# A change to a kernel

A Trainium2 kernel in Tile. Each change is traced through the code before it is run; then its result is given, and at the end why.

## The inputs

From the reference program:

~~~python
kernel_name = 'mk_seq_postln_d1_jaxref_r4_a7640d'
_drawn_inputs = setup_inputs
def setup_inputs(seed: int=0):
    np.random.seed(seed)
    _w = jnp.asarray
    def _L0_attn_setup():
        import jax, jax.numpy as jnp
        import numpy as np
        B, S, D, H = (2, 512, 512, 16)
        HD = D // H
        key = jax.random.key(seed)
        kx, kq, kk, kv, ko = jax.random.split(key, 5)
        scale = 1.0 / np.sqrt(D)
        return {'x': jax.random.normal(kx, (B, S, D), dtype=jnp.float32), 'wq': jax.random.normal(kq, (D, D), dtype=jnp.float32) * scale, 'wk': jax.random.normal(kk, (D, D), dtype=jnp.float32) * scale, 'wv': jax.random.normal(kv, (D, D), dtype=jnp.float32) * scale, 'wo': jax.random.normal(ko, (D, D), dtype=jnp.float32) * scale}
    _L0_attn_in = _L0_attn_setup()
    def _L0_ffn_setup():
        import jax, jax.numpy as jnp
        import numpy as np
        RANK = 64
        SCALING = 1.0 / RANK
        TEMPERATURE = 1.0
        key = jax.random.key(seed)
        k_x, k_a, k_b, k_w = jax.random.split(key, 4)
        B_, S, D = (4, 512, 512)
        E, R, O = (8, RANK, 512)
        x = jax.random.normal(k_x, (B_, S, D), dtype=jnp.float32)
        A = jax.random.normal(k_a, (E, R, D), dtype=jnp.float32) * (1.0 / np.sqrt(D))
        Bw = jax.random.normal(k_b, (E, O, R), dtype=jnp.float32) * 0.02
        Wr = jax.random.normal(k_w, (E, D), dtype=jnp.float32) * (1.0 / np.sqrt(D))
        br = jnp.zeros((E,), dtype=jnp.float32)
        return {'x': x, 'A': A, 'B': Bw, 'Wr': Wr, 'br': br}
    _L0_ffn_in = _L0_ffn_setup()
    _d = {'L0_attn_x': _L0_attn_in['x'], 'L0_attn_wq': _L0_attn_in['wq'], 'L0_attn_wk': _L0_attn_in['wk'], 'L0_attn_wv': _L0_attn_in['wv'], 'L0_attn_wo': _L0_attn_in['wo'], 'L0_ffn_A': _L0_ffn_in['A'], 'L0_ffn_B': _L0_ffn_in['B'], 'L0_ffn_Wr': _L0_ffn_in['Wr'], 'L0_ffn_br': _L0_ffn_in['br']}
    _x0 = _d['L0_attn_x']
    _d['L0_attn_x'] = jax.random.normal(jax.random.fold_in(jax.random.key(seed), 1), (4, 1024, 512), dtype=_x0.dtype)
    del _x0
    return _d
def setup_inputs(seed=0):
    import zlib
    import numpy as np
    out = dict(_drawn_inputs(seed))
    spreads = {'L0_ffn_br': (0.0, 0.8)}
    factors = {'L0_ffn_A': 8.0, 'L0_ffn_B': 8.0, 'L0_ffn_Wr': 8.0}
    for name, (base, spread) in spreads.items():
        noise = np.random.default_rng([zlib.crc32(name.encode()), seed]).standard_normal(out[name].shape)
        drawn = base * np.exp(spread * noise) if base else spread * noise
        out[name] = jnp.asarray(drawn.astype(out[name].dtype))
    for name, factor in factors.items():
        out[name] = (out[name] * factor).astype(out[name].dtype)
    return out
~~~

## The kernel

This version passes the check below.

~~~python
from contextlib import ExitStack
import concourse.bass as bass
import concourse.tile as tile
from concourse import mybir
from concourse.bass import ts
from concourse.masks import make_identity
from concourse._compat import with_exitstack
F32 = mybir.dt.float32
AF = mybir.ActivationFunctionType
ALU = mybir.AluOpType
AX = mybir.AxisListType
PSUM = bass.MemoryType.PSUM
P = 128
HD = 32
GH = P // HD
TB = 512
EPS = 1e-5
def spread(*lists):
    placed = [((i + 0.5) / len(w), n, f) for n, w in enumerate(lists) for i, f in enumerate(w)]
    return [f for _, _, f in sorted(placed, key=lambda x: x[:2])]
@with_exitstack
def attention_then_experts(
    ctx: ExitStack,
    tc: tile.TileContext,
    x: bass.AP,
    xt: bass.AP,
    wq: bass.AP,
    wk: bass.AP,
    wv: bass.AP,
    wo: bass.AP,
    wa: bass.AP,
    wb: bass.AP,
    wr: bass.AP,
    br: bass.AP,
    out: bass.AP,
    rank: int,
):
    nc = tc.nc
    B, S, D = x.shape
    E = wr.shape[1]
    C = D // P
    NK = S // P
    NB = S // TB
    NT = TB // P
    assert E * rank == D and P % rank == 0
    scaling = 1.0 / rank
    const = ctx.enter_context(tc.tile_pool(name="const", bufs=1))
    p1 = ctx.enter_context(tc.tile_pool(name="p1", bufs=1))
    p2 = ctx.enter_context(tc.tile_pool(name="p2", bufs=2))
    ps_s = ctx.enter_context(tc.tile_pool(name="ps_s", bufs=2, space=PSUM))
    ps_o = ctx.enter_context(tc.tile_pool(name="ps_o", bufs=1, space=PSUM))
    ps_m = ctx.enter_context(tc.tile_pool(name="ps_m", bufs=3, space=PSUM))
    def weight(name, src, eng):
        w = const.tile([P, C, src.shape[1]], F32, tag=name, name=name)
        eng.dma_start(w, src.rearrange("(c p) o -> p c o", p=P))
        return w
    def load_xt(b):
        t = p1.tile([P, C, S], F32, tag="xT", name=f"xT_{b}")
        src = xt[b].rearrange("(c p) s -> p c s", p=P)
        for n in range(NB):
            eng = (nc.sync, nc.scalar)[n % 2] if b == 0 else nc.sync
            eng.dma_start(t[:, :, ts(n, TB)], src[:, :, ts(n, TB)])
        return t
    wq_sb = weight("wq", wq, nc.sync)
    wk_sb = weight("wk", wk, nc.scalar)
    xT = {0: load_xt(0)}
    wv_sb = weight("wv", wv, nc.gpsimd)
    wo_sb = weight("wo", wo, nc.sync)
    wr_sb = weight("wr", wr, nc.gpsimd)
    wa_sb = weight("wa", wa, nc.sync)
    wb_sb = weight("wb", wb, nc.gpsimd)
    br_sb = const.tile([P, E], F32, tag="br", name="br_sb")
    nc.gpsimd.dma_start(br_sb, br.to_broadcast((P, E)))
    ident = const.tile([P, P], F32, tag="ident", name="ident")
    make_identity(nc, ident)
    eps = const.tile([P, 1], F32, tag="eps", name="eps")
    nc.gpsimd.memset(eps, EPS)
    rev = const.tile([P, NT, E], F32, tag="rev", name="rev")
    for e in range(E):
        nc.gpsimd.memset(rev[:, :, e], float(E - e))
    expand = const.tile([E, D], F32, tag="expand", name="expand")
    nc.gpsimd.memset(expand, 1.0)
    nc.gpsimd.affine_select(
        out=expand, in_=expand, compare_op=ALU.is_ge, fill=0.0, base=0, pattern=[[1, D]], channel_multiplier=-rank
    )
    nc.gpsimd.affine_select(
        out=expand, in_=expand, compare_op=ALU.is_ge, fill=0.0, base=rank - 1, pattern=[[-1, D]], channel_multiplier=rank
    )
    units = [(b, g) for b in range(B) for g in range(C)]
    qT, kT, vS, aT = {}, {}, {}, {}
    def project_qk(b, g):
        q_t = p2.tile([P, S], F32, tag="qT", name=f"qT_{b}_{g}")
        k_t = p2.tile([P, S], F32, tag="kT", name=f"kT_{b}_{g}")
        qT[b, g], kT[b, g] = q_t, k_t
        def block(dst, w, n, copy):
            def f():
                ps = ps_m.tile([P, TB], F32, tag="m", name="ps_qk")
                for c in range(C):
                    nc.tensor.matmul(
                        ps, w[:, c, ts(g, P)], xT[b][:, c, ts(n, TB)], start=(c == 0), stop=(c == C - 1)
                    )
                copy(dst[:, ts(n, TB)], ps)
            return f
        return [
            block(dst, w, n, copy)
            for n in range(NB)
            for dst, w, copy in ((q_t, wq_sb, nc.scalar.copy), (k_t, wk_sb, nc.vector.tensor_copy))
        ]
    def project_v(b):
        v_t = p2.tile([P, NK, D], F32, tag="v", name=f"v_{b}")
        vS[b] = v_t
        def row(t):
            def f():
                ps = ps_m.tile([P, TB], F32, tag="m", name="ps_v")
                for c in range(C):
                    nc.tensor.matmul(
                        ps[:, :D], xT[b][:, c, ts(t, P)], wv_sb[:, c, :], start=(c == 0), stop=(c == C - 1)
                    )
                nc.scalar.copy(v_t[:, t, :], ps[:, :D])
            return f
        return [row(t) for t in range(NK)]
    def before(u):
        if u == len(units):
            return []
        b, g = units[u]
        work = project_qk(b, g) + (project_v(b) if g == 0 else [])
        if g == C - 1 and b + 1 < B:
            work.insert(2 * NB, lambda: xT.update({b + 1: load_xt(b + 1)}))
        return work
    def attend(u):
        b, g = units[u]
        den = p2.tile([P, NK, GH], F32, tag="dn", name=f"den_{b}_{g}")
        acc, weights = {}, {}
        def softmax(t, heads):
            rows = [slice(j * HD, (j + 1) * HD) for j in heads]
            tiles = [ps_s.tile([P, NB, TB], F32, tag="s", name="ps_s") for _ in heads]
            for n in range(NB):
                for ps, r in zip(tiles, rows):
                    nc.tensor.matmul(ps[:, n, :], qT[b, g][r, ts(t, P)], kT[b, g][r, ts(n, TB)], start=True, stop=True)
            probs = []
            for ps, j in zip(tiles, heads):
                neg = p2.tile([P, 1], F32, tag="neg", name="neg", bufs=4)
                nc.vector.tensor_reduce(neg, ps, axis=AX.XY, op=ALU.max, negate=True)
                pr = p2.tile([P, NK, P], F32, tag="p", name="probs", bufs=3)
                nc.scalar.activation(
                    pr.rearrange("p k q -> p (k q)"),
                    ps.rearrange("p n q -> p (n q)"),
                    AF.Exp,
                    bias=neg,
                    accum_out=den[:, t, j : j + 1],
                )
                probs.append(pr)
            return probs
        def turn(t, heads, probs):
            for j, pr in zip(heads, probs):
                w = p2.tile([P, NK, P], F32, tag="w", name="weights", bufs=5)
                for i in range(2):
                    ps = ps_m.tile([P, NK // 2, P], F32, tag="m", name="ps_w")
                    for k in range(NK // 2):
                        nc.tensor.transpose(ps[:, k, :], pr[:, i * (NK // 2) + k, :], ident)
                    copy = nc.vector.tensor_copy if i else nc.scalar.copy
                    copy(w[:, ts(i, NK // 2), :], ps)
                weights[t, j] = w
        def combine(t):
            n = t // NT
            if t % NT == 0:
                acc[n] = ps_o.tile([P, NT, P], F32, tag="o", name="ps_acc")
            for k in range(NK):
                for j in range(GH):
                    nc.tensor.matmul(
                        acc[n][j * HD : (j + 1) * HD, t % NT, :],
                        vS[b][:, k, g * P + j * HD : g * P + (j + 1) * HD],
                        weights[t, j][:, k, :],
                        start=(k == 0),
                        stop=(k == NK - 1),
                    )
            if t % NT == NT - 1:
                divide(n)
        def divide(n):
            rec = p2.tile([P, NT, GH], F32, tag="rec", name="rec")
            nc.vector.reciprocal(rec, den[:, ts(n, NT), :])
            wide = p1.tile([P, NT, GH, HD], F32, tag="recT", name="wide")
            nc.gpsimd.tensor_copy(wide, rec.unsqueeze(3).to_broadcast((P, NT, GH, HD)))
            ps = ps_m.tile([P, NT, P], F32, tag="m", name="ps_rec")
            for i in range(NT):
                nc.tensor.transpose(ps[:, i, :], wide[:, i, :, :].rearrange("p h d -> p (h d)"), ident)
            recT = p1.tile([P, NT, P], F32, tag="recT", name="recT")
            nc.scalar.copy(recT, ps)
            if n == 0:
                aT[b, g] = p2.tile([P, S], F32, tag="aT", name=f"aT_{b}_{g}", bufs=5)
            nc.vector.tensor_mul(aT[b, g][:, ts(n, TB)].rearrange("p (t q) -> p t q", q=P), acc[n], recT)
        late = []
        def step(t, heads):
            def f():
                probs = softmax(t, heads)
                if late:
                    finish(*late.pop())
                late.append((t, heads, probs))
            return f
        def finish(t, heads, probs):
            turn(t, heads, probs)
            if heads[-1] == GH - 1:
                combine(t)
        pairs = [(j, j + 1) for j in range(0, GH, 2)]
        return [step(t, heads) for t in range(NK) for heads in pairs] + [lambda: finish(*late.pop())]
    def after(b, n):
        s = {}
        def load():
            s["h"] = p2.tile([P, NT, D], F32, tag="h", name=f"h_{b}_{n}")
            nc.sync.dma_start(s["h"], x[b, ts(n, TB), :].rearrange("(t p) d -> p t d", p=P))
        def stats(t):
            if t == 0:
                s["mv"] = p2.tile([P, NT, 2], F32, tag="mv", name="mv")
            st = p2.tile([P, 6], F32, tag="st", name="st")
            nc.vector.bn_stats(st, s["h"][:, t, :])
            nc.vector.bn_aggr(s["mv"][:, t, :], st)
        def norm():
            std = p2.tile([P, NT], F32, tag="std", name="std")
            nc.scalar.activation(std, s["mv"][:, :, 1], AF.Sqrt, bias=eps)
            rstd = p2.tile([P, NT], F32, tag="rstd", name="rstd")
            nc.vector.reciprocal(rstd, std)
            for t in range(NT):
                nc.vector.tensor_scalar(
                    s["h"][:, t, :], s["h"][:, t, :], s["mv"][:, t, 0:1], rstd[:, t : t + 1], ALU.subtract, ALU.mult
                )
        def project(t):
            def f():
                ps = ps_m.tile([P, TB], F32, tag="m", name="ps_wo")
                for c in range(C):
                    nc.tensor.matmul(
                        ps[:, :D],
                        aT[b, c][:, n * TB + t * P : n * TB + (t + 1) * P],
                        wo_sb[:, c, :],
                        start=(c == 0),
                        stop=(c == C - 1),
                    )
                nc.vector.tensor_add(s["h"][:, t, :], ps[:, :D], s["h"][:, t, :])
                stats(t)
            return f
        def turn(t):
            def f():
                if t == 0:
                    s["hT"] = p1.tile([P, C, TB], F32, tag="hT", name="hT")
                ps = ps_m.tile([P, C, P], F32, tag="m", name="ps_hT")
                for c in range(C):
                    nc.tensor.transpose(ps[:, c, :], s["h"][:, t, ts(c, P)], ident)
                nc.scalar.copy(s["hT"][:, :, ts(t, P)], ps)
            return f
        def route():
            ps = ps_m.tile([P, NT, E], F32, tag="m", name="ps_lg")
            for t in range(NT):
                for c in range(C):
                    nc.tensor.matmul(
                        ps[:, t, :], s["hT"][:, c, ts(t, P)], wr_sb[:, c, :], start=(c == 0), stop=(c == C - 1)
                    )
            every = (P, NT, E)
            lg = p2.tile([P, NT, E], F32, tag="lg", name="lg")
            nc.vector.tensor_add(lg, ps, br_sb.unsqueeze(1).to_broadcast(every))
            top = p2.tile([P, NT], F32, tag="top", name="top")
            nc.vector.tensor_reduce(top, lg, axis=AX.X, op=ALU.max)
            nc.vector.tensor_sub(lg, lg, top.unsqueeze(2).to_broadcast(every))
            ex = p2.tile([P, NT, E], F32, tag="ex", name="ex")
            nc.scalar.activation(ex, lg, AF.Exp)
            den = p2.tile([P, NT], F32, tag="den", name="den")
            nc.vector.tensor_reduce(den, ex, axis=AX.X, op=ALU.add)
            gate = p2.tile([P, NT], F32, tag="gate", name="gate")
            nc.vector.reciprocal(gate, den)
            nc.vector.tensor_scalar_mul(gate, gate, scaling)
            pick = p2.tile([P, NT, E], F32, tag="pick", name="pick")
            nc.vector.tensor_scalar(pick, lg, 0.0, None, ALU.is_equal)
            nc.vector.tensor_mul(pick, pick, rev)
            first = p2.tile([P, NT], F32, tag="first", name="first")
            nc.vector.tensor_reduce(first, pick, axis=AX.X, op=ALU.max)
            nc.vector.tensor_tensor(pick, pick, first.unsqueeze(2).to_broadcast(every), ALU.is_equal)
            nc.vector.tensor_mul(pick, pick, gate.unsqueeze(2).to_broadcast(every))
            pt = ps_m.tile([P, TB], F32, tag="m", name="ps_gate")
            for t in range(NT):
                nc.tensor.matmul(pt[:E, ts(t, P)], pick[:, t, :], ident, start=True, stop=True)
            s["gT"] = p2.tile([E, TB], F32, tag="gT", name="gT")
            nc.scalar.copy(s["gT"], pt[:E, :])
        def up(k):
            def f():
                if k == 0:
                    s["u"] = p1.tile([P, C, TB], F32, tag="u", name="u")
                pg = ps_m.tile([P, TB], F32, tag="m", name="ps_g")
                nc.tensor.matmul(pg, expand[:, ts(k, P)], s["gT"], start=True, stop=True)
                nc.scalar.copy(s["u"][:, k, :], pg)
                ps = ps_m.tile([P, TB], F32, tag="m", name="ps_up")
                for c in range(C):
                    nc.tensor.matmul(
                        ps, wa_sb[:, c, ts(k, P)], s["hT"][:, c, :], start=(c == 0), stop=(c == C - 1)
                    )
                nc.vector.tensor_mul(s["u"][:, k, :], ps, s["u"][:, k, :])
            return f
        def down(t):
            def f():
                ps = ps_m.tile([P, TB], F32, tag="m", name="ps_dn")
                for k in range(C):
                    nc.tensor.matmul(
                        ps[:, :D], s["u"][:, k, ts(t, P)], wb_sb[:, k, :], start=(k == 0), stop=(k == C - 1)
                    )
                nc.vector.tensor_add(s["h"][:, t, :], ps[:, :D], s["h"][:, t, :])
                stats(t)
            return f
        def store():
            norm()
            nc.sync.dma_start(out[b, ts(n, TB), :].rearrange("(t p) d -> p t d", p=P), s["h"])
        tiles = range(NT)
        return (
            [load] + [project(t) for t in tiles] + [norm],
            [turn(t) for t in tiles] + [route] + [up(k) for k in range(C)],
            [down(t) for t in tiles] + [store],
        )
    for f in before(0):
        f()
    for u, (b, g) in enumerate(units):
        rest = sum(after(b - 1, g), []) if b > 0 and g < NB else []
        for f in spread(attend(u), before(u + 1), rest):
            f()
    last = [after(B - 1, n) for n in range(NB)]
    ends = list(last[0][0])
    for n, (_, experts, rest) in enumerate(last):
        ends += spread(experts, last[n + 1][0] if n + 1 < NB else []) + rest
    for f in ends:
        f()
def kernel(
    L0_attn_x, L0_attn_wq, L0_attn_wk, L0_attn_wv, L0_attn_wo, L0_ffn_A, L0_ffn_B, L0_ffn_Wr, L0_ffn_br
):
    import numpy as np
    import concourse.bacc as bacc
    from concourse.bass_utils import run_bass_kernel_spmd
    x, A, Bw, br = (np.asarray(a) for a in (L0_attn_x, L0_ffn_A, L0_ffn_B, L0_ffn_br))
    E, R, D = A.shape
    layouts = {
        "x": x,
        "xt": x.transpose(0, 2, 1),
        "wq": np.asarray(L0_attn_wq).T,
        "wk": np.asarray(L0_attn_wk).T,
        "wv": np.asarray(L0_attn_wv).T,
        "wo": np.asarray(L0_attn_wo).T,
        "wa": A.reshape(E * R, D).T,
        "wb": Bw.transpose(0, 2, 1).reshape(E * R, -1),
        "wr": np.asarray(L0_ffn_Wr).T,
        "br": br.reshape(1, E),
    }
    nc = bacc.Bacc("TRN2", target_bir_lowering=False, num_devices=1)
    arrays, args = {}, []
    for name, a in layouts.items():
        a = np.ascontiguousarray(a)
        arrays[f"in_{name}"] = a
        args.append(nc.dram_tensor(f"in_{name}", a.shape, mybir.dt.from_np(a.dtype), kind="ExternalInput").ap())
    args.append(nc.dram_tensor("out_0", x.shape, F32, kind="ExternalOutput").ap())
    with tile.TileContext(nc) as tc:
        attention_then_experts(tc, *args, R)
    r = run_bass_kernel_spmd(nc, [arrays], core_ids=[0])
    return r.results[0]["out_0"]
~~~

## The check

Each version is built for the chip and then run in the instruction-level simulator with its race detector on. The run must end, and the outputs must be finite and agree with the reference within bounds. A version can fail by a data race, a semaphore race, a deadlock, NaN or inf, wrong values, a read of memory that it has not written, or a refusal by the build. The simulator fills memory that was never written with NaN and refuses most reads of bytes that still belong to an earlier tile. Tile gives a tile its slot at its first write; tiles of one tag take their slots in the order in which the code first writes them, while other ready work may be reordered; a deadlock over slots is found when the kernel is built.

## Change 1, to the kernel above

~~~diff
--- before.py
+++ after.py
@@ -6,6 +6,7 @@
 from concourse.masks import make_identity
 from concourse._compat import with_exitstack
 F32 = mybir.dt.float32
+BF16 = mybir.dt.bfloat16
 AF = mybir.ActivationFunctionType
 ALU = mybir.AluOpType
 AX = mybir.AxisListType
@@ -13,11 +14,17 @@
 P = 128
 HD = 32
 GH = P // HD
-TB = 512
+QC = 256
+NP = 3
 EPS = 1e-5
-def spread(*lists):
-    placed = [((i + 0.5) / len(w), n, f) for n, w in enumerate(lists) for i, f in enumerate(w)]
-    return [f for _, _, f in sorted(placed, key=lambda x: x[:2])]
+class InOrder:
+    def __init__(self, tc, engine):
+        self.tc, self.engine = tc, engine
+    def __getattr__(self, name):
+        build = getattr(self.engine, name)
+        def call(*args, **kwargs):
+            return self.tc.keep_in_program_order(build(*args, **kwargs))
+        return call
 @with_exitstack
 def attention_then_experts(
     ctx: ExitStack,
@@ -36,293 +43,431 @@
     rank: int,
 ):
     nc = tc.nc
+    pe, act, dve, pool, sync = (InOrder(tc, e) for e in (nc.tensor, nc.scalar, nc.vector, nc.gpsimd, nc.sync))
     B, S, D = x.shape
     E = wr.shape[1]
     C = D // P
     NK = S // P
-    NB = S // TB
-    NT = TB // P
-    assert E * rank == D and P % rank == 0
+    NQ = S // QC
+    TQ = QC // P
+    NS = 2 * NK
+    HT = NK // 2
+    assert E * rank == D and P % rank == 0 and NS == NQ * NK // 2
     scaling = 1.0 / rank
     const = ctx.enter_context(tc.tile_pool(name="const", bufs=1))
-    p1 = ctx.enter_context(tc.tile_pool(name="p1", bufs=1))
-    p2 = ctx.enter_context(tc.tile_pool(name="p2", bufs=2))
-    ps_s = ctx.enter_context(tc.tile_pool(name="ps_s", bufs=2, space=PSUM))
-    ps_o = ctx.enter_context(tc.tile_pool(name="ps_o", bufs=1, space=PSUM))
-    ps_m = ctx.enter_context(tc.tile_pool(name="ps_m", bufs=3, space=PSUM))
-    def weight(name, src, eng):
+    work = ctx.enter_context(tc.tile_pool(name="work", bufs=2))
+    psum = ctx.enter_context(tc.tile_pool(name="psum", bufs=1, space=PSUM))
+    banks = [psum.tile([P, 512], F32, tag=f"bank{i}", name=f"bank{i}") for i in range(8)]
+    turn_of = [0]
+    def bank():
+        turn_of[0] += 1
+        return banks[(turn_of[0] - 1) % len(banks)]
+    def weight(name, src):
         w = const.tile([P, C, src.shape[1]], F32, tag=name, name=name)
-        eng.dma_start(w, src.rearrange("(c p) o -> p c o", p=P))
-        return w
-    def load_xt(b):
-        t = p1.tile([P, C, S], F32, tag="xT", name=f"xT_{b}")
-        src = xt[b].rearrange("(c p) s -> p c s", p=P)
-        for n in range(NB):
-            eng = (nc.sync, nc.scalar)[n % 2] if b == 0 else nc.sync
-            eng.dma_start(t[:, :, ts(n, TB)], src[:, :, ts(n, TB)])
+        return w, lambda eng: eng.dma_start(w, src.rearrange("(c p) o -> p c o", p=P))
+    def load_xt(b, n):
+        t = work.tile([P, C, QC], F32, tag="xT", name="xT", bufs=3)
+        sync.dma_start(t, xt[b].rearrange("(c p) s -> p c s", p=P)[:, :, ts(n, QC)])
         return t
-    wq_sb = weight("wq", wq, nc.sync)
-    wk_sb = weight("wk", wk, nc.scalar)
-    xT = {0: load_xt(0)}
-    wv_sb = weight("wv", wv, nc.gpsimd)
-    wo_sb = weight("wo", wo, nc.sync)
-    wr_sb = weight("wr", wr, nc.gpsimd)
-    wa_sb = weight("wa", wa, nc.sync)
-    wb_sb = weight("wb", wb, nc.gpsimd)
+    wq_sb, load_wq = weight("wq", wq)
+    wk_sb, load_wk = weight("wk", wk)
+    wv_sb, load_wv = weight("wv", wv)
+    wo_sb, load_wo = weight("wo", wo)
+    wr_sb, load_wr = weight("wr", wr)
+    wa_sb, load_wa = weight("wa", wa)
+    wb_sb, load_wb = weight("wb", wb)
+    load_wq(sync)
+    load_wk(act)
+    ident = const.tile([P, P], F32, tag="ident", name="ident")
+    make_identity(nc, ident)
+    ident_b = const.tile([P, P], BF16, tag="ident_b", name="ident_b")
+    pool.tensor_copy(ident_b, ident)
+    ones_b = const.tile([P, P], BF16, tag="ones_b", name="ones_b")
+    pool.memset(ones_b, 1.0)
+    ones = const.tile([P, HD], F32, tag="ones", name="ones")
+    pool.memset(ones, 1.0)
+    power = const.tile([P, TQ], F32, tag="power", name="power")
+    pool.memset(power, -0.5)
+    rev = const.tile([P, TQ, E], F32, tag="rev", name="rev")
+    for e in range(E):
+        pool.memset(rev[:, :, e], float(E - e))
+    expand_f = work.tile([NP * E, D], F32, tag="both", name="expand_f")
+    pool.memset(expand_f, 0.0)
+    for i in range(NP):
+        pool.affine_select(
+            out=expand_f.rearrange("p (e r) -> p e r", r=rank),
+            in_=expand_f.rearrange("p (e r) -> p e r", r=rank),
+            compare_op=ALU.not_equal,
+            fill=1.0,
+            base=-i * E,
+            pattern=[[-1, E], [0, rank]],
+            channel_multiplier=1,
+        )
+    expand = const.tile([NP * E, D], BF16, tag="expand", name="expand")
+    pool.tensor_copy(expand, expand_f)
+    spread_m = [const.tile([P, HT, GH, HD], BF16, tag=f"sm{i}", name=f"sm{i}") for i in range(2)]
+    for t in spread_m:
+        pool.memset(t, 0.0)
+    load_wv(nc.gpsimd)
+    load_wo(nc.gpsimd)
+    load_wr(nc.gpsimd)
+    load_wa(nc.gpsimd)
+    load_wb(nc.gpsimd)
     br_sb = const.tile([P, E], F32, tag="br", name="br_sb")
     nc.gpsimd.dma_start(br_sb, br.to_broadcast((P, E)))
-    ident = const.tile([P, P], F32, tag="ident", name="ident")
-    make_identity(nc, ident)
-    eps = const.tile([P, 1], F32, tag="eps", name="eps")
-    nc.gpsimd.memset(eps, EPS)
-    rev = const.tile([P, NT, E], F32, tag="rev", name="rev")
-    for e in range(E):
-        nc.gpsimd.memset(rev[:, :, e], float(E - e))
-    expand = const.tile([E, D], F32, tag="expand", name="expand")
-    nc.gpsimd.memset(expand, 1.0)
-    nc.gpsimd.affine_select(
-        out=expand, in_=expand, compare_op=ALU.is_ge, fill=0.0, base=0, pattern=[[1, D]], channel_multiplier=-rank
-    )
-    nc.gpsimd.affine_select(
-        out=expand, in_=expand, compare_op=ALU.is_ge, fill=0.0, base=rank - 1, pattern=[[-1, D]], channel_multiplier=rank
-    )
+    def split(n, parts, name):
+        r = n
+        for i in range(1, NP):
+            rest = work.tile(list(n.shape), F32, tag=name, name=name, bufs=4)
+            dve.tensor_tensor(rest, r, parts[i - 1], ALU.subtract)
+            dve.tensor_copy(parts[i], rest)
+            r = rest
     units = [(b, g) for b in range(B) for g in range(C)]
-    qT, kT, vS, aT = {}, {}, {}, {}
-    def project_qk(b, g):
-        q_t = p2.tile([P, S], F32, tag="qT", name=f"qT_{b}_{g}")
-        k_t = p2.tile([P, S], F32, tag="kT", name=f"kT_{b}_{g}")
-        qT[b, g], kT[b, g] = q_t, k_t
-        def block(dst, w, n, copy):
-            def f():
-                ps = ps_m.tile([P, TB], F32, tag="m", name="ps_qk")
+    qk, vS, mT, aT, top, probs, dens = {}, {}, {}, {}, {}, {}, {}
+    def project_qk(u, n):
+        b, g = units[u]
+        s = {}
+        def load():
+            s["x"] = load_xt(b, n)
+        def run():
+            if n == 0:
+                qk[u] = work.tile([P, 2, S], F32, tag="qk", name="qk", bufs=3)
+            ps = bank()
+            for i, w in enumerate((wq_sb, wk_sb)):
                 for c in range(C):
-                    nc.tensor.matmul(
-                        ps, w[:, c, ts(g, P)], xT[b][:, c, ts(n, TB)], start=(c == 0), stop=(c == C - 1)
+                    pe.matmul(
+                        ps[:, ts(i, QC)], w[:, c, ts(g, P)], s["x"][:, c, :], start=(c == 0), stop=(c == C - 1)
                     )
-                copy(dst[:, ts(n, TB)], ps)
-            return f
-        return [
-            block(dst, w, n, copy)
-            for n in range(NB)
-            for dst, w, copy in ((q_t, wq_sb, nc.scalar.copy), (k_t, wk_sb, nc.vector.tensor_copy))
-        ]
-    def project_v(b):
-        v_t = p2.tile([P, NK, D], F32, tag="v", name=f"v_{b}")
-        vS[b] = v_t
+            act.copy(qk[u][:, :, ts(n, QC)], ps.rearrange("p (i q) -> p i q", q=QC))
+        return load, run
+    def project_v(b, n):
+        s = {}
+        def load():
+            s["x"] = load_xt(b, n)
         def row(t):
             def f():
-                ps = ps_m.tile([P, TB], F32, tag="m", name="ps_v")
+                if n == 0 and t == 0:
+                    vS[b] = [work.tile([P, NK, D // 2], F32, tag="v", name="v", bufs=3) for _ in range(2)]
+                ps = bank()
                 for c in range(C):
-                    nc.tensor.matmul(
-                        ps[:, :D], xT[b][:, c, ts(t, P)], wv_sb[:, c, :], start=(c == 0), stop=(c == C - 1)
-                    )
-                nc.scalar.copy(v_t[:, t, :], ps[:, :D])
+                    pe.matmul(ps, s["x"][:, c, ts(t, P)], wv_sb[:, c, :], start=(c == 0), stop=(c == C - 1))
+                for i in range(2):
+                    act.copy(vS[b][i][:, n * TQ + t, :], ps[:, ts(i, D // 2)])
             return f
-        return [row(t) for t in range(NK)]
-    def before(u):
-        if u == len(units):
-            return []
+        return [(load if t == 0 else None, row(t)) for t in range(TQ)]
+    def scores(u, s):
+        t, n = divmod(s, 2)
+        if s == 0:
+            top[u] = work.tile([P, NK, GH, 2], F32, tag="top", name="top")
+        tiles = [bank() for _ in range(GH)]
+        for j, ps in enumerate(tiles):
+            r = slice(j * HD, (j + 1) * HD)
+            pe.matmul(ps, qk[u][r, 0, ts(t, P)], qk[u][r, 1, ts(n, 512)], start=True, stop=True)
+        for j, ps in enumerate(tiles):
+            dve.tensor_reduce(top[u][:, t, j, n : n + 1], ps, axis=AX.X, op=ALU.max, negate=True)
+        if s % (NS // 2) == NS // 2 - 1:
+            h = s // (NS // 2)
+            a, c = (top[u][:, ts(h, HT), :, i] for i in range(2))
+            m = work.tile([P, HT, GH], F32, tag="m", name="m")
+            parts = [spread_m[h][:, :, :, i] for i in range(NP)]
+            dve.tensor_tensor(m, a, c, ALU.min)
+            dve.tensor_tensor(parts[0], a, c, ALU.min)
+            split(m, parts, "mrest")
+    def turn_m(u, h):
+        ps = bank()
+        for t in range(HT):
+            pe.matmul(
+                ps[:, ts(t, P)], spread_m[h][:, t, :, :].rearrange("p j i -> p (j i)"), ident_b, start=True, stop=True
+            )
+        mT[u, h] = work.tile([P, HT * P], BF16, tag="mT", name="mT", bufs=3)
+        act.copy(mT[u, h], ps)
+    def weigh(u, s):
+        c, kp = divmod(s, NK // 2)
+        h, off = divmod(c * QC, HT * P)
+        tiles = [bank() for _ in range(GH)]
+        rows = [slice(j * HD, (j + 1) * HD) for j in range(GH)]
+        for j, ps in enumerate(tiles):
+            r = slice(j * HD, j * HD + NP)
+            pe.matmul(
+                ps.rearrange("p (k q) -> p k q", q=QC),
+                ones_b[r, :],
+                mT[u, h][r, off : off + QC].unsqueeze(1).to_broadcast((NP, 2, QC)),
+                start=True,
+                stop=False,
+            )
+        for k in range(2):
+            for r, ps in zip(rows, tiles):
+                pe.matmul(
+                    ps[:, ts(k, QC)],
+                    qk[u][r, 1, ts(2 * kp + k, P)],
+                    qk[u][r, 0, ts(c, QC)],
+                    start=False,
+                    stop=(k == 1),
+                )
+        pr = work.tile([P, 2, GH, QC], F32, tag="probs", name="probs", bufs=5)
+        probs[u, c, kp] = pr
+        for j, ps in enumerate(tiles):
+            act.activation(pr[:, :, j, :], ps.rearrange("p (k q) -> p k q", q=QC), AF.Exp)
+        if kp == 0:
+            dens[u, c] = work.tile([P, GH * QC], F32, tag="dens", name="dens")
+            pool.tensor_add(
+                dens[u, c],
+                pr[:, 0].rearrange("p j q -> p (j q)"),
+                pr[:, 1].rearrange("p j q -> p (j q)"),
+            )
+        else:
+            for k in range(2):
+                pool.tensor_add(dens[u, c], dens[u, c], pr[:, k].rearrange("p j q -> p (j q)"))
+    def combine(u, c):
         b, g = units[u]
-        work = project_qk(b, g) + (project_v(b) if g == 0 else [])
-        if g == C - 1 and b + 1 < B:
-            work.insert(2 * NB, lambda: xT.update({b + 1: load_xt(b + 1)}))
-        return work
-    def attend(u):
-        b, g = units[u]
-        den = p2.tile([P, NK, GH], F32, tag="dn", name=f"den_{b}_{g}")
-        acc, weights = {}, {}
-        def softmax(t, heads):
-            rows = [slice(j * HD, (j + 1) * HD) for j in heads]
-            tiles = [ps_s.tile([P, NB, TB], F32, tag="s", name="ps_s") for _ in heads]
-            for n in range(NB):
-                for ps, r in zip(tiles, rows):
-                    nc.tensor.matmul(ps[:, n, :], qT[b, g][r, ts(t, P)], kT[b, g][r, ts(n, TB)], start=True, stop=True)
-            probs = []
-            for ps, j in zip(tiles, heads):
-                neg = p2.tile([P, 1], F32, tag="neg", name="neg", bufs=4)
-                nc.vector.tensor_reduce(neg, ps, axis=AX.XY, op=ALU.max, negate=True)
-                pr = p2.tile([P, NK, P], F32, tag="p", name="probs", bufs=3)
-                nc.scalar.activation(
-                    pr.rearrange("p k q -> p (k q)"),
-                    ps.rearrange("p n q -> p (n q)"),
-                    AF.Exp,
-                    bias=neg,
-                    accum_out=den[:, t, j : j + 1],
+        ps = bank()
+        v = vS[b][g // 2]
+        for k in range(NK):
+            for j in range(GH):
+                col = (g % 2) * P + j * HD
+                pe.matmul(
+                    ps[j * HD : (j + 1) * HD, 0:QC],
+                    v[:, k, col : col + HD],
+                    probs[u, c, k // 2][:, k % 2, j, :],
+                    start=(k == 0),
+                    stop=(k == NK - 1),
                 )
-                probs.append(pr)
-            return probs
-        def turn(t, heads, probs):
-            for j, pr in zip(heads, probs):
-                w = p2.tile([P, NK, P], F32, tag="w", name="weights", bufs=5)
-                for i in range(2):
-                    ps = ps_m.tile([P, NK // 2, P], F32, tag="m", name="ps_w")
-                    for k in range(NK // 2):
-                        nc.tensor.transpose(ps[:, k, :], pr[:, i * (NK // 2) + k, :], ident)
-                    copy = nc.vector.tensor_copy if i else nc.scalar.copy
-                    copy(w[:, ts(i, NK // 2), :], ps)
-                weights[t, j] = w
-        def combine(t):
-            n = t // NT
-            if t % NT == 0:
-                acc[n] = ps_o.tile([P, NT, P], F32, tag="o", name="ps_acc")
-            for k in range(NK):
-                for j in range(GH):
-                    nc.tensor.matmul(
-                        acc[n][j * HD : (j + 1) * HD, t % NT, :],
-                        vS[b][:, k, g * P + j * HD : g * P + (j + 1) * HD],
-                        weights[t, j][:, k, :],
-                        start=(k == 0),
-                        stop=(k == NK - 1),
-                    )
-            if t % NT == NT - 1:
-                divide(n)
-        def divide(n):
-            rec = p2.tile([P, NT, GH], F32, tag="rec", name="rec")
-            nc.vector.reciprocal(rec, den[:, ts(n, NT), :])
-            wide = p1.tile([P, NT, GH, HD], F32, tag="recT", name="wide")
-            nc.gpsimd.tensor_copy(wide, rec.unsqueeze(3).to_broadcast((P, NT, GH, HD)))
-            ps = ps_m.tile([P, NT, P], F32, tag="m", name="ps_rec")
-            for i in range(NT):
-                nc.tensor.transpose(ps[:, i, :], wide[:, i, :, :].rearrange("p h d -> p (h d)"), ident)
-            recT = p1.tile([P, NT, P], F32, tag="recT", name="recT")
-            nc.scalar.copy(recT, ps)
-            if n == 0:
-                aT[b, g] = p2.tile([P, S], F32, tag="aT", name=f"aT_{b}_{g}", bufs=5)
-            nc.vector.tensor_mul(aT[b, g][:, ts(n, TB)].rearrange("p (t q) -> p t q", q=P), acc[n], recT)
-        late = []
-        def step(t, heads):
-            def f():
-                probs = softmax(t, heads)
-                if late:
-                    finish(*late.pop())
-                late.append((t, heads, probs))
-            return f
-        def finish(t, heads, probs):
-            turn(t, heads, probs)
-            if heads[-1] == GH - 1:
-                combine(t)
-        pairs = [(j, j + 1) for j in range(0, GH, 2)]
-        return [step(t, heads) for t in range(NK) for heads in pairs] + [lambda: finish(*late.pop())]
-    def after(b, n):
-        s = {}
+        for j in range(GH):
+            pe.matmul(
+                ps[j * HD : (j + 1) * HD, QC : 2 * QC], ones, dens[u, c][:, ts(j, QC)], start=True, stop=True
+            )
+        both = work.tile([P, 2 * QC], F32, tag="both", name="both")
+        act.copy(both, ps)
+        dve.reciprocal(both[:, QC:], both[:, QC:])
+        aT[b, g, c] = work.tile([P, QC], F32, tag="aT", name="aT", bufs=17)
+        dve.tensor_mul(aT[b, g, c], both[:, :QC], both[:, QC:])
+    def after(b, n, late=False):
+        s = {"h": {}}
+        every = (P, TQ, E)
         def load():
-            s["h"] = p2.tile([P, NT, D], F32, tag="h", name=f"h_{b}_{n}")
-            nc.sync.dma_start(s["h"], x[b, ts(n, TB), :].rearrange("(t p) d -> p t d", p=P))
+            for t in range(TQ):
+                s["h"][t] = work.tile([P, D], F32, tag="h", name="h", bufs=6)
+                sync.dma_start(s["h"][t], x[b, ts(n * TQ + t, P), :])
         def stats(t):
             if t == 0:
-                s["mv"] = p2.tile([P, NT, 2], F32, tag="mv", name="mv")
-            st = p2.tile([P, 6], F32, tag="st", name="st")
-            nc.vector.bn_stats(st, s["h"][:, t, :])
-            nc.vector.bn_aggr(s["mv"][:, t, :], st)
+                s["mv"] = work.tile([P, TQ, 2], F32, tag="mv", name="mv")
+            st = work.tile([P, 6], F32, tag="st", name="st")
+            dve.bn_stats(st, s["h"][t])
+            dve.bn_aggr(s["mv"][:, t, :], st)
+            if t == TQ - 1:
+                var = work.tile([P, TQ], F32, tag="var", name="var")
+                pool.tensor_scalar_add(var, s["mv"][:, :, 1], EPS)
+                s["rstd"] = work.tile([P, TQ], F32, tag="rstd", name="rstd")
+                pool.tensor_tensor(s["rstd"], var, power, ALU.pow)
         def norm():
-            std = p2.tile([P, NT], F32, tag="std", name="std")
-            nc.scalar.activation(std, s["mv"][:, :, 1], AF.Sqrt, bias=eps)
-            rstd = p2.tile([P, NT], F32, tag="rstd", name="rstd")
-            nc.vector.reciprocal(rstd, std)
-            for t in range(NT):
-                nc.vector.tensor_scalar(
-                    s["h"][:, t, :], s["h"][:, t, :], s["mv"][:, t, 0:1], rstd[:, t : t + 1], ALU.subtract, ALU.mult
+            for t in range(TQ):
+                dve.tensor_scalar(
+                    s["h"][t], s["h"][t], s["mv"][:, t, 0:1], s["rstd"][:, t : t + 1], ALU.subtract, ALU.mult
                 )
         def project(t):
             def f():
-                ps = ps_m.tile([P, TB], F32, tag="m", name="ps_wo")
+                ps = bank()
                 for c in range(C):
-                    nc.tensor.matmul(
-                        ps[:, :D],
-                        aT[b, c][:, n * TB + t * P : n * TB + (t + 1) * P],
-                        wo_sb[:, c, :],
-                        start=(c == 0),
-                        stop=(c == C - 1),
-                    )
-                nc.vector.tensor_add(s["h"][:, t, :], ps[:, :D], s["h"][:, t, :])
+                    pe.matmul(ps, aT[b, c, n][:, ts(t, P)], wo_sb[:, c, :], start=(c == 0), stop=(c == C - 1))
+                dve.tensor_add(s["h"][t], ps, s["h"][t])
                 stats(t)
             return f
-        def turn(t):
-            def f():
-                if t == 0:
-                    s["hT"] = p1.tile([P, C, TB], F32, tag="hT", name="hT")
-                ps = ps_m.tile([P, C, P], F32, tag="m", name="ps_hT")
+        def turn():
+            if late:
+                room = work.tile([P, 2, GH, QC], F32, tag="probs", name="room", bufs=5)
+                s["hT"], s["u"] = room[:, 0], room[:, 1]
+            else:
+                s["hT"] = work.tile([P, C, QC], F32, tag="hT", name="hT", bufs=1)
+            for t in range(TQ):
+                ps = bank()
                 for c in range(C):
-                    nc.tensor.transpose(ps[:, c, :], s["h"][:, t, ts(c, P)], ident)
-                nc.scalar.copy(s["hT"][:, :, ts(t, P)], ps)
-            return f
-        def route():
-            ps = ps_m.tile([P, NT, E], F32, tag="m", name="ps_lg")
-            for t in range(NT):
+                    pe.transpose(ps[:, ts(c, P)], s["h"][t][:, ts(c, P)], ident)
+                act.copy(s["hT"][:, :, ts(t, P)], ps.rearrange("p (c q) -> p c q", q=P))
+        def logits():
+            ps = bank()[:, : TQ * E].rearrange("p (t e) -> p t e", e=E)
+            for t in range(TQ):
                 for c in range(C):
-                    nc.tensor.matmul(
+                    pe.matmul(
                         ps[:, t, :], s["hT"][:, c, ts(t, P)], wr_sb[:, c, :], start=(c == 0), stop=(c == C - 1)
                     )
-            every = (P, NT, E)
-            lg = p2.tile([P, NT, E], F32, tag="lg", name="lg")
-            nc.vector.tensor_add(lg, ps, br_sb.unsqueeze(1).to_broadcast(every))
-            top = p2.tile([P, NT], F32, tag="top", name="top")
-            nc.vector.tensor_reduce(top, lg, axis=AX.X, op=ALU.max)
-            nc.vector.tensor_sub(lg, lg, top.unsqueeze(2).to_broadcast(every))
-            ex = p2.tile([P, NT, E], F32, tag="ex", name="ex")
-            nc.scalar.activation(ex, lg, AF.Exp)
-            den = p2.tile([P, NT], F32, tag="den", name="den")
-            nc.vector.tensor_reduce(den, ex, axis=AX.X, op=ALU.add)
-            gate = p2.tile([P, NT], F32, tag="gate", name="gate")
-            nc.vector.reciprocal(gate, den)
-            nc.vector.tensor_scalar_mul(gate, gate, scaling)
-            pick = p2.tile([P, NT, E], F32, tag="pick", name="pick")
-            nc.vector.tensor_scalar(pick, lg, 0.0, None, ALU.is_equal)
-            nc.vector.tensor_mul(pick, pick, rev)
-            first = p2.tile([P, NT], F32, tag="first", name="first")
-            nc.vector.tensor_reduce(first, pick, axis=AX.X, op=ALU.max)
-            nc.vector.tensor_tensor(pick, pick, first.unsqueeze(2).to_broadcast(every), ALU.is_equal)
-            nc.vector.tensor_mul(pick, pick, gate.unsqueeze(2).to_broadcast(every))
-            pt = ps_m.tile([P, TB], F32, tag="m", name="ps_gate")
-            for t in range(NT):
-                nc.tensor.matmul(pt[:E, ts(t, P)], pick[:, t, :], ident, start=True, stop=True)
-            s["gT"] = p2.tile([E, TB], F32, tag="gT", name="gT")
-            nc.scalar.copy(s["gT"], pt[:E, :])
-        def up(k):
+            lg = s["lg"] = work.tile([P, TQ, E], F32, tag="lg", name="lg")
+            dve.tensor_add(lg, ps, br_sb.unsqueeze(1).to_broadcast(every))
+            best = work.tile([P, TQ], F32, tag="best", name="best")
+            dve.tensor_reduce(best, lg, axis=AX.X, op=ALU.max)
+            dve.tensor_sub(lg, lg, best.unsqueeze(2).to_broadcast(every))
+            s["ex"] = work.tile([P, TQ, E], F32, tag="ex", name="ex")
+            act.activation(s["ex"], lg, AF.Exp)
+        def gate():
+            lg = s["lg"]
+            den = work.tile([P, TQ], F32, tag="den", name="den")
+            dve.tensor_reduce(den, s["ex"], axis=AX.X, op=ALU.add)
+            gt = work.tile([P, TQ], F32, tag="gate", name="gate")
+            dve.reciprocal(gt, den)
+            dve.tensor_scalar_mul(gt, gt, scaling)
+            pick = work.tile([P, TQ, E], F32, tag="pick", name="pick")
+            dve.tensor_scalar(pick, lg, 0.0, None, ALU.is_equal)
+            dve.tensor_mul(pick, pick, rev)
+            first = work.tile([P, TQ], F32, tag="first", name="first")
+            dve.tensor_reduce(first, pick, axis=AX.X, op=ALU.max)
+            dve.tensor_tensor(pick, pick, first.unsqueeze(2).to_broadcast(every), ALU.is_equal)
+            dve.tensor_mul(pick, pick, gt.unsqueeze(2).to_broadcast(every))
+            s["g3"] = work.tile([P, TQ, NP, E], BF16, tag="g3", name="g3")
+            parts = [s["g3"][:, :, i, :] for i in range(NP)]
+            dve.tensor_copy(parts[0], pick)
+            split(pick, parts, "grest")
+        def turn_gate():
+            ps = bank()
+            for t in range(TQ):
+                pe.matmul(
+                    ps[: NP * E, ts(t, P)],
+                    s["g3"][:, t, :, :].rearrange("p i e -> p (i e)"),
+                    ident_b,
+                    start=True,
+                    stop=True,
+                )
+            s["gT"] = work.tile([NP * E, QC], BF16, tag="gT", name="gT")
+            act.copy(s["gT"], ps[: NP * E, :QC])
+        def up(k2):
             def f():
-                if k == 0:
-                    s["u"] = p1.tile([P, C, TB], F32, tag="u", name="u")
-                pg = ps_m.tile([P, TB], F32, tag="m", name="ps_g")
-                nc.tensor.matmul(pg, expand[:, ts(k, P)], s["gT"], start=True, stop=True)
-                nc.scalar.copy(s["u"][:, k, :], pg)
-                ps = ps_m.tile([P, TB], F32, tag="m", name="ps_up")
-                for c in range(C):
-                    nc.tensor.matmul(
-                        ps, wa_sb[:, c, ts(k, P)], s["hT"][:, c, :], start=(c == 0), stop=(c == C - 1)
-                    )
-                nc.vector.tensor_mul(s["u"][:, k, :], ps, s["u"][:, k, :])
+                if k2 == 0 and not late:
+                    s["u"] = work.tile([P, C, QC], F32, tag="u", name="u", bufs=1)
+                u = s["u"][:, ts(k2, 2), :]
+                pg, ps = bank(), bank()
+                for i in range(2):
+                    pe.matmul(pg[:, ts(i, QC)], expand[:, ts(2 * k2 + i, P)], s["gT"], start=True, stop=True)
+                act.copy(u, pg.rearrange("p (i q) -> p i q", q=QC))
+                for i in range(2):
+                    for c in range(C):
+                        pe.matmul(
+                            ps[:, ts(i, QC)],
+                            wa_sb[:, c, ts(2 * k2 + i, P)],
+                            s["hT"][:, c, :],
+                            start=(c == 0),
+                            stop=(c == C - 1),
+                        )
+                dve.tensor_mul(u, ps.rearrange("p (i q) -> p i q", q=QC), u)
             return f
         def down(t):
             def f():
-                ps = ps_m.tile([P, TB], F32, tag="m", name="ps_dn")
+                ps = bank()
                 for k in range(C):
-                    nc.tensor.matmul(
-                        ps[:, :D], s["u"][:, k, ts(t, P)], wb_sb[:, k, :], start=(k == 0), stop=(k == C - 1)
-                    )
-                nc.vector.tensor_add(s["h"][:, t, :], ps[:, :D], s["h"][:, t, :])
+                    pe.matmul(ps, s["u"][:, k, ts(t, P)], wb_sb[:, k, :], start=(k == 0), stop=(k == C - 1))
+                dve.tensor_add(s["h"][t], ps, s["h"][t])
                 stats(t)
             return f
         def store():
             norm()
-            nc.sync.dma_start(out[b, ts(n, TB), :].rearrange("(t p) d -> p t d", p=P), s["h"])
-        tiles = range(NT)
-        return (
-            [load] + [project(t) for t in tiles] + [norm],
-            [turn(t) for t in tiles] + [route] + [up(k) for k in range(C)],
-            [down(t) for t in tiles] + [store],
-        )
-    for f in before(0):
+            for t in range(TQ):
+                sync.dma_start(out[b, ts(n * TQ + t, P), :], s["h"][t])
+        first = [project(t) for t in range(TQ)]
+        light = [norm, turn, logits, gate, turn_gate]
+        second = [up(k) for k in range(C // 2)] + [down(t) for t in range(TQ)]
+        return load, first, light, second, store
+    steps = [(u, s) for u in range(-1, len(units)) for s in range(NS)]
+    fill = {at: [] for at in range(len(steps) + NS)}
+    small = {at: [] for at in range(len(steps) + 8 * NS)}
+    early = {at: [] for at in range(len(steps) + NS)}
+    def at(u, s):
+        return (u + 1) * NS + s
+    def put(where, load, run):
+        fill[where].append(run)
+        if load:
+            early[max(where - 2, 0)].append(load)
+    free = {u: [] for u in range(-1, len(units) + 1)}
+    for u in range(-1, len(units)):
+        slots = list(range(NS))
+        if u >= 0:
+            for c in range(NQ):
+                where = at(u, (c + 1) * (NS // NQ))
+                fill.setdefault(where, []).append(lambda u=u, c=c: combine(u, c))
+            slots = [s for s in slots if s % (NS // NQ)]
+        if u == -1:
+            others = [p for n in range(NQ) for p in project_v(0, n)]
+            others += [project_qk(1, n) for n in range(NQ)]
+            for i, (load, run) in enumerate(others):
+                put(at(-1, (i * NS) // len(others)), load, run)
+            continue
+        b, g = units[u]
+        for n in range(NQ):
+            if u + 2 < len(units):
+                put(at(u, 4 * n + 1), *project_qk(u + 2, n))
+        slots = [s for s in slots if s % 4 != 1]
+        if g >= C // 2 and b + 1 < B:
+            vs = [p for n in range(NQ) for p in project_v(b + 1, n)]
+            mine = vs[(g - C // 2) * NK // 2 : (g - C // 2 + 1) * NK // 2]
+            for i, p in enumerate(mine):
+                put(at(u, 4 * i + 2), *p)
+            slots = [s for s in slots if s % 4 != 2]
+        free[u] = slots
+    def pipeline(blocks):
+        order = list(blocks[0][1])
+        for i, blk in enumerate(blocks):
+            if i + 1 < len(blocks):
+                order += blocks[i + 1][1]
+            order += blk[3]
+        return order
+    def place(blocks, places, gap):
+        order = pipeline(blocks)
+        seat = {}
+        for where, run in zip(places, order):
+            fill.setdefault(where, []).append(run)
+            seat[id(run)] = where
+        before = 0
+        for load, first, light, second, store in blocks:
+            early.setdefault(max(seat[id(first[0])] - 3, 0), []).append(load)
+            w = max(seat[id(first[-1])], before) + 1
+            before = seat[id(second[C // 2 - 1])]
+            for i, f in enumerate(light):
+                small.setdefault(w + i * gap, []).append(f)
+            assert w + (len(light) - 1) * gap <= seat[id(second[0])], "too near"
+            small.setdefault(seat[id(second[-1])] + 1, []).append(store)
+    for b in range(1, B):
+        places = [at(u, s) for u in range(b * C, (b + 1) * C) for s in free[u]]
+        place([after(b - 1, n) for n in range(NQ)], places, 1)
+    for n in range(NQ):
+        load, run = project_qk(0, n)
+        load()
+        run()
+    for i, (u, s) in enumerate(steps):
+        for f in early.get(i, []):
+            f()
+        if u >= 0:
+            weigh(u, s)
+        if u + 1 < len(units):
+            scores(u + 1, s)
+        for h in range(2):
+            if u + 1 < len(units) and (s + 0) == h * (NS // 2) + NS // 2 - 1:
+                small.setdefault(i + 1, []).insert(0, lambda u=u, h=h: turn_m(u + 1, h))
+        for f in small.get(i, []):
+            f()
+        for f in fill.get(i, []):
+            f()
+    for f in fill.get(len(steps), []):
         f()
-    for u, (b, g) in enumerate(units):
-        rest = sum(after(b - 1, g), []) if b > 0 and g < NB else []
-        for f in spread(attend(u), before(u + 1), rest):
-            f()
-    last = [after(B - 1, n) for n in range(NB)]
-    ends = list(last[0][0])
-    for n, (_, experts, rest) in enumerate(last):
-        ends += spread(experts, last[n + 1][0] if n + 1 < NB else []) + rest
-    for f in ends:
+    blocks = [after(B - 1, n, late=True) for n in range(NQ)]
+    order, loads = [], {0: [0, 1]}
+    for n, part in ((0, 1), (1, 1), (2, 1), (0, 3), (1, 3), (3, 1), (2, 3), (3, 3)):
+        if part == 1 and n + 1 < NQ and n > 0:
+            loads.setdefault(len(order), []).append(n + 1)
+        order += [(n, f) for f in blocks[n][part]]
+    waiting = {}
+    for i, (n, f) in enumerate(order):
+        for k in loads.get(i, []):
+            blocks[k][0]()
+        if f is blocks[n][3][0]:
+            for g in waiting.pop(n, []):
+                g()
         f()
+        for k in list(waiting):
+            waiting[k].pop(0)()
+            if not waiting[k]:
+                del waiting[k]
+        if f is blocks[n][1][-1]:
+            waiting[n] = list(blocks[n][2])
+        if f is blocks[n][3][-1]:
+            waiting[n] = [blocks[n][4]]
+    for g in sum(waiting.values(), []):
+        g()
 def kernel(
     L0_attn_x, L0_attn_wq, L0_attn_wk, L0_attn_wv, L0_attn_wo, L0_ffn_A, L0_ffn_B, L0_ffn_Wr, L0_ffn_br
 ):
~~~

### Trace

1. Inventory, in diff order.
- Header: `BF16`, `QC=256`, `NP=3`, and an `InOrder` wrapper around five engines.
- Pools: `const`, `work` (bufs=2 by default) and one PSUM pool of eight permanent tiles handed out by `bank()`.
- Constants: `ident_b`, `ones_b`, `ones`, `power`, `expand` in bf16, `spread_m`.
- Attention: `project_qk`, `project_v`, `scores`, `turn_m`, `weigh` and `combine` touch tags xT(3), qk(3), v(3), top(2), mT(3), probs(5), dens(2), both(2), aT(17).
- `after`: tags h(6), hT(1), u(1) and small ones; with `late`, a probs tile holds hT and u.
- Schedule: tables `fill`, `small`, `early`, `place`, the main loop, then a tail over `order`, `loads` and `waiting`.

2. Space, in bytes per partition. Const: six weights 49152, wr 128, ident 512, ident_b 256, ones_b 256, ones 128, power 8, rev 64, expand 1024, spread_m 2048, br 32, which is 53608. Large work tags: xT 12288, qk 24576, v 24576, probs 40960, dens 8192, both 4096, aT 17408, h 12288, mT 3072, hT 4096, u 4096, which is 155648. Small work tags: top 512, m 128, mrest 256, mv 32, st 48, six of 16 make 96, lg/ex/pick 384, g3 192, grest 256, gT 1024, which is 2928. The sum is 212184; padding the tiny tiles to 32 bytes adds about 360. Usable space is about 208 KiB. It fits narrowly.

3. Are the maxima right? `scores` stores negated maxima of both 512-key halves; `ALU.min` of them is minus the full maximum. `scores` and `split` form three bf16 parts, and the rest of `spread_m` is zeroed by `pool.memset(t, 0.0)`. `turn_m` multiplies by `ident_b`, giving rows j*32+i. In `weigh`, `ones_b[r, :]` with three rows sums the parts over all 512 columns with start=True, and the two K·Q matmuls follow with start=False. One start per bank, so the PSUM page of the Trainium skill (accumulation adds where the written bit is set) gives scores minus maximum. The values are right.

4. Row tiles: heads j = 0..3 use rows 32j but four separate banks. Every bank is read by ACT or DVE before it comes round again, so two row tiles never write one bank unordered. In `combine`, heads write different quadrants; the `ones` matmuls start only after all eight k, and clear bits but not the data in columns 0:256. Numerator and denominator survive.

5. When is mT ready? `turn_m(u+1,0)` is placed at s=8 of unit u, and `turn_m(u+1,1)` at s=0 of unit u+1. `weigh(u+1,0)` reads half 0; half 1 is first read at s=8 (c=2). Both writes come earlier.

6. Slots in the main loop. qk: `project_qk(u+2,0)` at s=1 makes u, u+1, u+2, three of three. probs: at s=4 weigh writes the fifth, then `combine(u,0)` reads four; the sixth comes at s=5. v: the next batch's pair starts at unit g=2, s=2, after `combine` of g=1, c=3 at s=0; one old plus two new make three. xT in unit -1: loads at 0,0,3,6,8,10,11,12, runs at 0/1,2/4,5/6,8/9,10,12,13,14; at step 12 three are live. None of these exceeds its count.

7. aT and h in the main loop. Places per unit are 8,8,4,4 = 24, and `pipeline` makes 4*(2+4) = 24. Seats: block 0 projects at 2,3 and ends at 15; block 1 projects at 6,7; block 2 at unit 1, 2,3; block 3 at unit 1, 14,15. aT number 18 is written at s=8 after two blocks of old ones were read. h loads: block 0 at s=-1, block 1 at 3, block 2 at 15 of unit 0: six tiles. Block 0 stores at unit 1, s=0; block 3 loads at unit 1, s=11, with blocks 1 and 2 live: six again. The limit is met exactly here.

8. The same count in the tail. `order, loads = [], {0: [0, 1]}`. Pair (0,1): n > 0 is false; order grows to 2. Pair (1,1): `loads[2] = [2]`; order grows to 4. Pair (2,1): n=2 > 0 and 3 < 4, so `loads[4] = [3]`; order grows to 6. Then (0,3) takes indices 6..9. So at i=0 blocks 0 and 1 write four h tiles, at i=2 block 2 writes two more, and at i=4 block 3 asks for tiles seven and eight of a tag with `bufs=6`.

9. Could block 0 have released its h by i=4? Its tiles are read by projections at i=0,1, by norm, by `turn`, by `down` at i=8,9, and by `store`, which is put in `waiting[0]` only when `f is blocks[n][3][-1]`, that is i=9. Blocks 1 and 2 store later still. The earlier h tiles, of batch B-2 and before, are gone. So the seventh tile needs a release from an instruction written after it.

10. Could the load of block 3 simply be delayed? It is `sync.dma_start(s["h"][t], x[...])` with `sync` the `InOrder` wrapper, and block 0's store is `sync.dma_start(out[...], s["h"][t])`, also wrapped. By its name `keep_in_program_order` pins both on the sync engine in the order written: the load precedes the store. The load waits for the slot, the slot waits for the store, and the store waits behind the load. That closes a cycle. Its body is not printed; if it held nothing, the scheduler could slip the load later.

11. Remaining places. `room` takes probs slots: four late tiles of five, with `combine(15,3)` issued just before, so no clash. `affine_select` with not_equal fills 1 where p = i*E + e; right. `ALU.pow` on Pool takes two SBUF fp32 operands with var + EPS positive; the Trainium skill does not say whether Pool has pow. No Pool instruction touches PSUM. bf16 outputs go to SBUF only.

12. Weighing. The values, PSUM use and main-loop slots hold. The tail asks for eight h tiles where six exist, with the releasing store behind the asking load on one pinned queue. That holds on every schedule if the wrapper orders as named, and would be met while the build allocates slots. The forecast is a deadlock; the lesser risks are the narrow space and pow on Pool.

Verdict before the run: it deadlocks (chance of passing: 10 in 100).

### Result

The version deadlocked.

~~~text
DeadlockException: Deadlock detected!
Tile h_12702 (needed by I-12703, InstDMACopy from kernel.py::26) is waiting for a slot of tag 'h' (without tag= or offset=, a tile's tag is its name) of pool 'work' (bufs=6); all of that tag's slots are held by h_12635, h_12637, h_12639, h_12641, h_12664, h_12666.
If the tiles on a line above must be live at the same time, raise bufs= for their tag or give some of them another tag.
  line 498, in kernel: with tile.TileContext(nc) as tc:
~~~

## Trying a fix

Steps 8 to 10 found it. The six holders match the tiles of tail blocks 0, 1 and 2; `h_12702` is the first of block 3, asked at `loads[4]`. Block 0's `store` is written at i=10, so block 3's load must follow it, before its projection at i=14.

~~~diff
--- before.py
+++ after.py
@@ -446,8 +446,6 @@
         f()
     blocks = [after(B - 1, n, late=True) for n in range(NQ)]
-    order, loads = [], {0: [0, 1]}
+    order, loads = [], {0: [0, 1], 2: [2], 11: [3]}
     for n, part in ((0, 1), (1, 1), (2, 1), (0, 3), (1, 3), (3, 1), (2, 3), (3, 3)):
-        if part == 1 and n + 1 < NQ and n > 0:
-            loads.setdefault(len(order), []).append(n + 1)
         order += [(n, f) for f in blocks[n][part]]
     waiting = {}
~~~

Block 0's `store` is popped from `waiting` at the end of i=10. The load at i=11 then finds two released slots; blocks 1, 2 and 3 hold six in all. The small tail tags stay within two live tiles, and four `room` tiles fit five slots. No space is added. What the deadlock could have hidden is the narrow space total, pow on Pool or a value fault; these keep the chance below certain. Chance of passing: 77 in 100.

The patched version passed the check.

The run confirms that the version builds and passes once block 3's load is at index 11; the patched version was not run on a chip. The patch cures the fault for the check. It gives up some prefetch distance, index 11 instead of 4, yet the load stays ahead of the projection at 14. Index 12 would also follow the store. The literal indices fit only this `order`, with `NQ` = 4 and `TQ` = 2.

## Why change 1 failed

The deciding rule is that a load may not need a slot that is freed only by work written after it on the same engine, or by work that waits for it, where that engine is kept in program order. It comes from the code and the message, though the body of `keep_in_program_order` is not printed.

Before the change the tail had two blocks, since `NB` is 2, each with one `h` tile in a tag with two slots. No third tile was asked for there, and `nc.sync` was used without the wrapper.

On a chip. The build stops while the instructions are being ordered, so no program exists and nothing reaches a chip.

The trace in hindsight. The forecast before the first run was right. Steps 8 to 10 decided it. Step 10 rested on the unprinted body of `keep_in_program_order`; the results agree with its guess without printing the cycle.

Step 7 is false in "Places per unit are 8,8,4,4 = 24" for the final group. With b = 3, `b + 1 < B` fails, so the units give 8,8,8,8 = 32 places. The 24 runs end at unit 14, s = 15. Its conclusion of at most six live `h` tiles in the main loop survives.

The patched version keeps the same tiles and `ALU.pow`, so the doubts about space and pow on Pool are settled for this check.

To carry over. When loads are prefetched into a tag of fixed `bufs` on a queue kept in program order, list the order index of each load and of each releasing store on that same queue; a load that exceeds `bufs` must be written after the store that frees its slot.
